# New slot schedule for the layer-1 banks and for the tail stages (pair groups, dense, layer 2, top MLP)

A Trainium2 kernel in raw Bass, reviewed for correctness before it was run.

## The reference

~~~python
import numpy as np
import jax
import jax.numpy as jnp
def _softmax(x, axis=-1):
    return jax.nn.softmax(x, axis=axis)
def _gelu(x):
    return jax.nn.gelu(x, approximate=True)
def _silu(x):
    return jax.nn.silu(x)
def _sigmoid(x):
    return jax.nn.sigmoid(x)
def _layernorm(x, axis=-1, eps=1e-05):
    m = jnp.mean(x, axis=axis, keepdims=True)
    v = jnp.var(x, axis=axis, keepdims=True)
    return (x - m) / jnp.sqrt(v + eps)
def _scatter_add(tgt, idx, src, axis=0):
    return tgt.at[idx].add(src)
def _segment_sum(src, seg, n):
    return jax.ops.segment_sum(src, seg, n)
kernel_name = 'mk_dlrm_tower_d1_rec_r8_a4d2d5'
def setup_inputs(seed: int=0):
    np.random.seed(seed)
    _w = jnp.asarray
    def _rec_inputs():
        import jax
        import jax.numpy as jnp
        _tk = jax.random.key(seed)
        dense_ctx = jax.random.normal(jax.random.fold_in(_tk, 190), (1024, 16), jnp.float32)
        ids = jnp.stack([jax.random.randint(jax.random.fold_in(_tk, 200 + f), (1024,), 0, v, jnp.int32) for f, v in enumerate([125000, 12500, 125000, 125000, 1250, 1000, 1250, 125000, 1000, 1250, 1000, 125000, 125000, 1000, 125000, 125000, 1250, 125000, 1000, 12500, 125000, 125000, 12500, 125000, 1250, 12500, 1000, 1000, 12500, 1000, 1250, 12500, 1250, 1000, 1000, 12500, 1000, 125000, 1250])], axis=1)
        tbl_0 = 0.05 * jax.random.normal(jax.random.fold_in(_tk, 500 + 0), (125000, 16), jnp.float32)
        tbl_1 = 0.05 * jax.random.normal(jax.random.fold_in(_tk, 500 + 1), (12500, 16), jnp.float32)
        tbl_2 = 0.05 * jax.random.normal(jax.random.fold_in(_tk, 500 + 2), (125000, 16), jnp.float32)
        tbl_3 = 0.05 * jax.random.normal(jax.random.fold_in(_tk, 500 + 3), (125000, 16), jnp.float32)
        tbl_4 = 0.05 * jax.random.normal(jax.random.fold_in(_tk, 500 + 4), (1250, 16), jnp.float32)
        tbl_5 = 0.05 * jax.random.normal(jax.random.fold_in(_tk, 500 + 5), (1000, 16), jnp.float32)
        tbl_6 = 0.05 * jax.random.normal(jax.random.fold_in(_tk, 500 + 6), (1250, 16), jnp.float32)
        tbl_7 = 0.05 * jax.random.normal(jax.random.fold_in(_tk, 500 + 7), (125000, 16), jnp.float32)
        tbl_8 = 0.05 * jax.random.normal(jax.random.fold_in(_tk, 500 + 8), (1000, 16), jnp.float32)
        tbl_9 = 0.05 * jax.random.normal(jax.random.fold_in(_tk, 500 + 9), (1250, 16), jnp.float32)
        tbl_10 = 0.05 * jax.random.normal(jax.random.fold_in(_tk, 500 + 10), (1000, 16), jnp.float32)
        tbl_11 = 0.05 * jax.random.normal(jax.random.fold_in(_tk, 500 + 11), (125000, 16), jnp.float32)
        tbl_12 = 0.05 * jax.random.normal(jax.random.fold_in(_tk, 500 + 12), (125000, 16), jnp.float32)
        tbl_13 = 0.05 * jax.random.normal(jax.random.fold_in(_tk, 500 + 13), (1000, 16), jnp.float32)
        tbl_14 = 0.05 * jax.random.normal(jax.random.fold_in(_tk, 500 + 14), (125000, 16), jnp.float32)
        tbl_15 = 0.05 * jax.random.normal(jax.random.fold_in(_tk, 500 + 15), (125000, 16), jnp.float32)
        tbl_16 = 0.05 * jax.random.normal(jax.random.fold_in(_tk, 500 + 16), (1250, 16), jnp.float32)
        tbl_17 = 0.05 * jax.random.normal(jax.random.fold_in(_tk, 500 + 17), (125000, 16), jnp.float32)
        tbl_18 = 0.05 * jax.random.normal(jax.random.fold_in(_tk, 500 + 18), (1000, 16), jnp.float32)
        tbl_19 = 0.05 * jax.random.normal(jax.random.fold_in(_tk, 500 + 19), (12500, 16), jnp.float32)
        tbl_20 = 0.05 * jax.random.normal(jax.random.fold_in(_tk, 500 + 20), (125000, 16), jnp.float32)
        tbl_21 = 0.05 * jax.random.normal(jax.random.fold_in(_tk, 500 + 21), (125000, 16), jnp.float32)
        tbl_22 = 0.05 * jax.random.normal(jax.random.fold_in(_tk, 500 + 22), (12500, 16), jnp.float32)
        tbl_23 = 0.05 * jax.random.normal(jax.random.fold_in(_tk, 500 + 23), (125000, 16), jnp.float32)
        tbl_24 = 0.05 * jax.random.normal(jax.random.fold_in(_tk, 500 + 24), (1250, 16), jnp.float32)
        tbl_25 = 0.05 * jax.random.normal(jax.random.fold_in(_tk, 500 + 25), (12500, 16), jnp.float32)
        tbl_26 = 0.05 * jax.random.normal(jax.random.fold_in(_tk, 500 + 26), (1000, 16), jnp.float32)
        tbl_27 = 0.05 * jax.random.normal(jax.random.fold_in(_tk, 500 + 27), (1000, 16), jnp.float32)
        tbl_28 = 0.05 * jax.random.normal(jax.random.fold_in(_tk, 500 + 28), (12500, 16), jnp.float32)
        tbl_29 = 0.05 * jax.random.normal(jax.random.fold_in(_tk, 500 + 29), (1000, 16), jnp.float32)
        tbl_30 = 0.05 * jax.random.normal(jax.random.fold_in(_tk, 500 + 30), (1250, 16), jnp.float32)
        tbl_31 = 0.05 * jax.random.normal(jax.random.fold_in(_tk, 500 + 31), (12500, 16), jnp.float32)
        tbl_32 = 0.05 * jax.random.normal(jax.random.fold_in(_tk, 500 + 32), (1250, 16), jnp.float32)
        tbl_33 = 0.05 * jax.random.normal(jax.random.fold_in(_tk, 500 + 33), (1000, 16), jnp.float32)
        tbl_34 = 0.05 * jax.random.normal(jax.random.fold_in(_tk, 500 + 34), (1000, 16), jnp.float32)
        tbl_35 = 0.05 * jax.random.normal(jax.random.fold_in(_tk, 500 + 35), (12500, 16), jnp.float32)
        tbl_36 = 0.05 * jax.random.normal(jax.random.fold_in(_tk, 500 + 36), (1000, 16), jnp.float32)
        tbl_37 = 0.05 * jax.random.normal(jax.random.fold_in(_tk, 500 + 37), (125000, 16), jnp.float32)
        tbl_38 = 0.05 * jax.random.normal(jax.random.fold_in(_tk, 500 + 38), (1250, 16), jnp.float32)
        _rk = jax.random.fold_in(_tk, 7)
        W_top1 = 0.05 * jax.random.normal(jax.random.fold_in(_tk, 801), (400, 512), jnp.float32)
        W_top2 = 0.0441942 * jax.random.normal(jax.random.fold_in(_tk, 802), (512, 256), jnp.float32)
        W_top3 = 0.0625 * jax.random.normal(jax.random.fold_in(_tk, 803), (256, 1), jnp.float32)
        b_top1 = jnp.zeros((512,), jnp.float32)
        b_top2 = jnp.zeros((256,), jnp.float32)
        return (dense_ctx, ids, tbl_0, tbl_1, tbl_2, tbl_3, tbl_4, tbl_5, tbl_6, tbl_7, tbl_8, tbl_9, tbl_10, tbl_11, tbl_12, tbl_13, tbl_14, tbl_15, tbl_16, tbl_17, tbl_18, tbl_19, tbl_20, tbl_21, tbl_22, tbl_23, tbl_24, tbl_25, tbl_26, tbl_27, tbl_28, tbl_29, tbl_30, tbl_31, tbl_32, tbl_33, tbl_34, tbl_35, tbl_36, tbl_37, tbl_38, W_top1, b_top1, W_top2, b_top2, W_top3)
    dense_ctx, ids, tbl_0, tbl_1, tbl_2, tbl_3, tbl_4, tbl_5, tbl_6, tbl_7, tbl_8, tbl_9, tbl_10, tbl_11, tbl_12, tbl_13, tbl_14, tbl_15, tbl_16, tbl_17, tbl_18, tbl_19, tbl_20, tbl_21, tbl_22, tbl_23, tbl_24, tbl_25, tbl_26, tbl_27, tbl_28, tbl_29, tbl_30, tbl_31, tbl_32, tbl_33, tbl_34, tbl_35, tbl_36, tbl_37, tbl_38, W_top1, b_top1, W_top2, b_top2, W_top3 = _rec_inputs()
    def _L0_rec_setup():
        import jax, jax.numpy as jnp
        import numpy as np
        B, F0, D = (512, 39, 16)
        CIN = [128, 128, 128]
        def _cin_layer(X0, Xi, W, b):
            H = W.shape[0]
            F0_, Fi = (X0.shape[1], Xi.shape[1])
            Wr = W.reshape(H, F0_, Fi)
            return jnp.einsum('hjk,bjd,bkd->bhd', Wr, X0, Xi) + b[None, :, None]
        key = jax.random.key(seed)
        ks = jax.random.split(key, 4)
        x = jax.random.normal(ks[0], (B, F0, D), dtype=jnp.float32)
        fields = [F0] + CIN
        inp = {'embedded_features': x}
        for i in range(len(CIN)):
            cin = F0 * fields[i]
            cout = fields[i + 1]
            kw = jax.random.fold_in(ks[1], i)
            inp[f'W{i}'] = jax.random.normal(kw, (cout, cin), dtype=jnp.float32) / np.sqrt(cin)
            inp[f'b{i}'] = jnp.zeros((cout,), dtype=jnp.float32)
        return inp
    _L0_rec_all = _L0_rec_setup()
    _L0_rec_in = {k: v for k, v in _L0_rec_all.items() if k in ('W0', 'b0', 'W1', 'b1', 'W2', 'b2')}
    del _L0_rec_all
    return {'dense_ctx': dense_ctx, 'ids': ids, 'tbl_0': tbl_0, 'tbl_1': tbl_1, 'tbl_2': tbl_2, 'tbl_3': tbl_3, 'tbl_4': tbl_4, 'tbl_5': tbl_5, 'tbl_6': tbl_6, 'tbl_7': tbl_7, 'tbl_8': tbl_8, 'tbl_9': tbl_9, 'tbl_10': tbl_10, 'tbl_11': tbl_11, 'tbl_12': tbl_12, 'tbl_13': tbl_13, 'tbl_14': tbl_14, 'tbl_15': tbl_15, 'tbl_16': tbl_16, 'tbl_17': tbl_17, 'tbl_18': tbl_18, 'tbl_19': tbl_19, 'tbl_20': tbl_20, 'tbl_21': tbl_21, 'tbl_22': tbl_22, 'tbl_23': tbl_23, 'tbl_24': tbl_24, 'tbl_25': tbl_25, 'tbl_26': tbl_26, 'tbl_27': tbl_27, 'tbl_28': tbl_28, 'tbl_29': tbl_29, 'tbl_30': tbl_30, 'tbl_31': tbl_31, 'tbl_32': tbl_32, 'tbl_33': tbl_33, 'tbl_34': tbl_34, 'tbl_35': tbl_35, 'tbl_36': tbl_36, 'tbl_37': tbl_37, 'tbl_38': tbl_38, 'W_top1': W_top1, 'b_top1': b_top1, 'W_top2': W_top2, 'b_top2': b_top2, 'W_top3': W_top3, 'L0_rec_W0': _L0_rec_in['W0'], 'L0_rec_b0': _L0_rec_in['b0'], 'L0_rec_W1': _L0_rec_in['W1'], 'L0_rec_b1': _L0_rec_in['b1'], 'L0_rec_W2': _L0_rec_in['W2'], 'L0_rec_b2': _L0_rec_in['b2']}
def reference(dense_ctx, ids, tbl_0, tbl_1, tbl_2, tbl_3, tbl_4, tbl_5, tbl_6, tbl_7, tbl_8, tbl_9, tbl_10, tbl_11, tbl_12, tbl_13, tbl_14, tbl_15, tbl_16, tbl_17, tbl_18, tbl_19, tbl_20, tbl_21, tbl_22, tbl_23, tbl_24, tbl_25, tbl_26, tbl_27, tbl_28, tbl_29, tbl_30, tbl_31, tbl_32, tbl_33, tbl_34, tbl_35, tbl_36, tbl_37, tbl_38, W_top1, b_top1, W_top2, b_top2, W_top3, L0_rec_W0, L0_rec_b0, L0_rec_W1, L0_rec_b1, L0_rec_W2, L0_rec_b2):
    import jax
    import jax.numpy as jnp
    def _L0_rec_ref(embedded_features, W0, b0, W1, b1, W2, b2):
        import jax, jax.numpy as jnp
        import numpy as np
        B, F0, D = (512, 39, 16)
        CIN = [128, 128, 128]
        def _cin_layer(X0, Xi, W, b):
            H = W.shape[0]
            F0_, Fi = (X0.shape[1], Xi.shape[1])
            Wr = W.reshape(H, F0_, Fi)
            return jnp.einsum('hjk,bjd,bkd->bhd', Wr, X0, Xi) + b[None, :, None]
        X0 = embedded_features
        Ws = [(W0, b0), (W1, b1), (W2, b2)]
        Xi = X0
        res = []
        for W, b in Ws:
            Xi = _cin_layer(X0, Xi, W, b)
            res.append(Xi.sum(axis=2))
        return jnp.concatenate(res, axis=1)
    e = jnp.stack([tbl_0[ids[:, 0]], tbl_1[ids[:, 1]], tbl_2[ids[:, 2]], tbl_3[ids[:, 3]], tbl_4[ids[:, 4]], tbl_5[ids[:, 5]], tbl_6[ids[:, 6]], tbl_7[ids[:, 7]], tbl_8[ids[:, 8]], tbl_9[ids[:, 9]], tbl_10[ids[:, 10]], tbl_11[ids[:, 11]], tbl_12[ids[:, 12]], tbl_13[ids[:, 13]], tbl_14[ids[:, 14]], tbl_15[ids[:, 15]], tbl_16[ids[:, 16]], tbl_17[ids[:, 17]], tbl_18[ids[:, 18]], tbl_19[ids[:, 19]], tbl_20[ids[:, 20]], tbl_21[ids[:, 21]], tbl_22[ids[:, 22]], tbl_23[ids[:, 23]], tbl_24[ids[:, 24]], tbl_25[ids[:, 25]], tbl_26[ids[:, 26]], tbl_27[ids[:, 27]], tbl_28[ids[:, 28]], tbl_29[ids[:, 29]], tbl_30[ids[:, 30]], tbl_31[ids[:, 31]], tbl_32[ids[:, 32]], tbl_33[ids[:, 33]], tbl_34[ids[:, 34]], tbl_35[ids[:, 35]], tbl_36[ids[:, 36]], tbl_37[ids[:, 37]], tbl_38[ids[:, 38]]], axis=1)
    z = _L0_rec_ref(e, L0_rec_W0, L0_rec_b0, L0_rec_W1, L0_rec_b1, L0_rec_W2, L0_rec_b2)
    z = z.reshape(z.shape[0], -1)
    h = jnp.concatenate([z, dense_ctx], axis=1)
    h = jnp.maximum(h @ W_top1 + b_top1, 0.0)
    h = jnp.maximum(h @ W_top2 + b_top2, 0.0)
    y = h @ W_top3
    return y
_drawn_inputs = setup_inputs
def setup_inputs(seed=0):
    import zlib
    import numpy as np
    out = dict(_drawn_inputs(seed))
    spreads = {'b_top1': (0.0, 0.1),
     'b_top2': (0.0, 0.1),
     'L0_rec_b0': (0.0, 0.1),
     'L0_rec_b1': (0.0, 0.1),
     'L0_rec_b2': (0.0, 0.1)}
    factors = {'tbl_0': 8.0,
     'tbl_1': 5.95,
     'tbl_2': 5.292,
     'tbl_3': 6.94,
     'tbl_4': 8.0,
     'tbl_5': 8.0,
     'tbl_6': 8.0,
     'tbl_7': 6.675,
     'tbl_8': 8.0,
     'tbl_9': 8.0,
     'tbl_10': 8.0,
     'tbl_11': 6.498,
     'tbl_12': 8.0,
     'tbl_13': 8.0,
     'tbl_14': 4.382,
     'tbl_15': 5.485,
     'tbl_16': 8.0,
     'tbl_17': 8.0,
     'tbl_18': 8.0,
     'tbl_19': 6.032,
     'tbl_20': 7.159,
     'tbl_21': 8.0,
     'tbl_22': 8.0,
     'tbl_23': 8.0,
     'tbl_24': 8.0,
     'tbl_25': 7.21,
     'tbl_26': 5.699,
     'tbl_27': 8.0,
     'tbl_28': 8.0,
     'tbl_29': 8.0,
     'tbl_30': 6.55,
     'tbl_31': 6.526,
     'tbl_32': 8.0,
     'tbl_33': 6.36,
     'tbl_34': 8.0,
     'tbl_35': 7.126,
     'tbl_36': 8.0,
     'tbl_37': 6.634,
     'tbl_38': 8.0,
     'L0_rec_W0': 3.266}
    for name, (base, spread) in spreads.items():
        noise = np.random.default_rng([zlib.crc32(name.encode()), seed]).standard_normal(out[name].shape)
        drawn = base * np.exp(spread * noise) if base else spread * noise
        out[name] = jnp.asarray(drawn.astype(out[name].dtype))
    for name, factor in factors.items():
        out[name] = (out[name] * factor).astype(out[name].dtype)
    return out
~~~

## The kernel before

This version passed the check below.

Parts that the change does not touch are left out, as marked.

~~~python
import concourse.bass as bass
from concourse import mybir
from contextlib import ExitStack
F32 = mybir.dt.float32
F32R = mybir.dt.float32r
I32 = mybir.dt.int32
ALU = mybir.AluOpType
ACT = mybir.ActivationFunctionType
AX = mybir.AxisListType
P = 128
B = 1024
F = 39
D = 16
H = 128
BT = B // P
DC = 4
CH = D // DC
SHIFTS = (F + 1) // 2
SPT = 3
T0 = -(-SHIFTS // SPT)
FX = F + SHIFTS - 1
JB = 4
NB = -(-F // JB)
BANK_ORDER = (0, 1, 2, 9, 3, 4, 5, 6, 7, 8)
ACT_STEPS = (1, 4, 6, 9)
DVE_STEPS = tuple(s for s in range(NB) if s not in ACT_STEPS)
NA, ND1 = len(ACT_STEPS), len(DVE_STEPS)
PROD_SLOTS = NA
P_SLOTS = 2
B_SLOTS = 4
X2_SLOTS = 2
NG = P // 8
JX = F + 1
GU = NG + 5
TOP1, TOP2, ND = 512, 256, 16
SLOTS = DC * NB
EVERY = 5
S_PAIR, S_HI, S_LO, S_MM = -4, -3, -2, 2
S_X1, S_XL = 34, 35
S_X0, S_X0_OUT = 28, (29, 35, 37)
S_FIELDS = 20
G_AT = {((20 + 4 * g) // SLOTS, (20 + 4 * g) % SLOTS): g for g in range(NG)}
DENSE_AT = (2, 4)
W2_AT = {(2, 11 + 2 * n): n for n in range(13)}
TOP1_AT, TOP2_AT, TOP3_AT = (3, 3), (3, 13), (3, 18)
DIAG_AT = {(2, 2 + 7 * r): r for r in range(4)}
DIAG_PARTS = (1, 3)
GATHERS = 3
EARLY = 5
EARLY_FIELDS = GATHERS * EARLY
def fields(k):
    return min(JB, F - JB * k)
MACS_TO = [sum(fields(BANK_ORDER[s]) for s in DVE_STEPS[:n + 1]) for n in range(ND1)]
MACS = MACS_TO[-1]
def due(c, s, start):
    for ahead in (1, 2):
        t, off = divmod(s - (ahead - 1) * SLOTS - start, EVERY)
        if off == 0 and 0 <= t < T0:
            return c + ahead, t
    return None
def transposed_bank_order():
    order = {}
    for c in range(CH):
        steps = [((S_PAIR + EVERY * t) % SLOTS, "pair", t) for t in range(T0)] + [(S_X0, "x0", 0)]
        steps += [(s, "diag", r) for (cc, s), r in DIAG_AT.items() if cc == c]
        for _, kind, n in sorted(steps):
            order[c, kind, n] = len(order)
    return order
TR_ORDER = transposed_bank_order()
TR_PER_ITER = len(TR_ORDER)
def cin_tower(nc, dense_ctx, ids, tables, W_top1, b_top1, W_top2, b_top2, W_top3,
              W0, b0, W1, b1, W2, b2, out):
    x0_dram = nc.dram_tensor("x0_scratch", (FX, DC * P), F32, kind="Internal").ap()
    x2_dram = nc.dram_tensor("x2_scratch", (P * D, H), F32, kind="Internal").ap()
    ctx = ExitStack()
    with ctx:
        def sb(name, shape, dt=F32):
            return ctx.enter_context(nc.sbuf_tensor(name, shape, dt))
        def pb(name):
            return ctx.enter_context(nc.psum_tensor(name, [P, 512], F32))
        def sem(name):
            return ctx.enter_context(nc.semaphore(name))
        ident = sb("ident", [P, P])
        mask = sb("mask", [P, 8])
        ids_sb = sb("ids_sb", [P, F], I32)
        e_land = sb("e_land", [P, F, D])
        e_tr = sb("e_tr", [P, D, F])
# ... lines 88 to 109 left out
        x2t = sb("x2t", [P, X2_SLOTS, H])
        x2g = sb("x2g", [P, NG, H])
        diag = sb("diag", [P, NG, 8, JX])
        gram = sb("gram", [P, JX, P])
        w1raw = gram[:, :, :].rearrange("p j b -> p (j b)")
        w2raw = diag[:, :, :, :].rearrange("p g b j -> p (g b j)")
        W0N = (FX + 1) * F
# ... lines 117 to 121 left out
        b2sum = sb("b2sum", [P, 1])
        bt1 = sb("bt1", [P, TOP1 // P])
        bt2 = sb("bt2", [P, TOP2 // P])
        wt1 = sb("wt1", [P, 3, TOP1])
        wt1d = sb("wt1d", [ND, TOP1])
        wt2 = sb("wt2", [P, TOP1 // P, TOP2])
        wt3 = sb("wt3", [P, TOP2 // P])
        z0T = sb("z0T", [P, P])
        z2T = sb("z2T", [P, P])
        dn = sb("dn", [P, ND])
        dnT = sb("dnT", [ND, P])
        h1T = sb("h1T", [P, TOP1 // P, P])
        h2T = sb("h2T", [P, TOP2 // P, P])
        y_sb = sb("y_sb", [1, P])
        yd = [pb("yd0"), pb("yd1")]
        ya = [pb("ya0"), pb("ya1")]
        tr = [pb("tr0"), pb("tr1")]
        l0 = pb("l0")
        tail = pb("tail")
        consts_done = sem("consts_done")
        w0_loaded = sem("w0_loaded")
# ... lines 143 to 165 left out
        x1_split = sem("x1_split")
        z0_done = sem("z0_done")
        yd_ready = sem("yd_ready")
        ya_ready = sem("ya_ready")
# ... lines 170 to 176 left out
        dense_loaded = sem("dense_loaded")
        tail_ready = sem("tail_ready")
        tail_done = sem("tail_done")
        y_free = sem("y_free")
        idle_banks = (tail, tr[0], tr[1], l0)
        block = ctx.enter_context(nc.Block())
        def wait(eng, s, value):
            if not isinstance(value, int) or value > 0:
                eng.wait_ge(s, value)
        def iterations(eng, body, ends=1):
# ... lines 187 to 189 left out
            for i in range(BT - ends, BT):
                body(i)
        def first(i):
            return isinstance(i, int) and i == 0
        def last(i):
            return isinstance(i, int) and i == BT - 1
        def more(i, n):
            return not isinstance(i, int) or i + n < BT
        def tr_bank(c, kind, n):
            return tr[(T0 + 3 + TR_ORDER[c, kind, n]) % 2]
# ... lines 200 to 204 left out
        def wait_tr_free(eng, i, c, kind, n):
# ... lines 206 to 209 left out
            if kk == "pair":
                of = cc + 1 if S_PAIR + EVERY * nn >= 0 else cc + 2
                wait(eng, pairs_split, i * (CH * T0) + (of * T0 + nn + 1))
            elif kk == "x0":
                wait(eng, x0_out, i * (3 * CH) + ((cc + 2) * 3 + 2))
            else:
                wait(eng, diag_made, i * 4 + nn + 1)
        def rows(t):
            return (min(SHIFTS, SPT * (t + 1)) - SPT * t) * F
        @block.sync
        def _(sp):
            def ahead_of_wait(*values):
                for v in values:
                    if not isinstance(v, int):
                        sp.lower_val(v)
                return values
# ... lines 226 to 237 left out
            with nc.allow_non_contiguous_dma(reason="biases and the last layer's weights, once"):
# ... lines 239 to 243 left out
                sp.dma_start(wt3[:, :], W_top3.rearrange("(m p) o -> p (m o)", p=P)).then_inc(small_loaded, 16)
            sp.dma_start(wt1[:, :, :], W_top1[0:3 * H, :].rearrange("(k p) n -> p k n", p=P)).then_inc(small_loaded, 16)
            sp.dma_start(wt1d[:, :], W_top1[3 * H:3 * H + ND, :]).then_inc(small_loaded, 16)
            sp.dma_start(wt2[:, :, :], W_top2.rearrange("(k p) n -> p k n", p=P)).then_inc(small_loaded, 16)
            sp.wait_ge(w0_summed, SHIFTS)
            sp.dma_start(w2raw[:, 0:F * H], W2).then_inc(w2_loaded, 16)
# ... lines 250 to 284 left out
            def body(i):
                if not first(i):
                    load_dense(i - 1)
                for u in range(D):
                    if u == D - EARLY - 1 and more(i, 2):
                        load_ids(i + 2)
                    c, dd = divmod(u, DC)
                    if dd < 2 and not (last(i) and c == CH - 1):
                        for t in ((4, 5), (6,))[dd]:
                            load_x0s(i, c + 1, t)
                    if dd == 2 and not (last(i) and c >= CH - 2):
                        store_x0(i, c + 2)
                        load_x0a(i, c + 2)
                        for t in range(B_SLOTS):
                            load_x0s(i, c + 2, t)
                    loads, tiles = ahead_of_wait(i * 16, i * D + u + 1)
                    if u == 0 and not first(i):
                        wait(sp, x2_loaded[0], loads)
                        wait(sp, x2_loaded[1], loads)
                    wait(sp, x2_ready, tiles)
                    sp.dma_start(x2_rows[:, u, :], x2t[:, u % X2_SLOTS, :]).then_inc(x2_stored[u % X2_SLOTS], 16)
                stores, uses = ahead_of_wait((i + 1) * (16 * D // X2_SLOTS), i * GU)
                for n in range(X2_SLOTS):
                    wait(sp, x2_stored[n], stores)
                if not first(i):
                    wait(sp, tail_done, uses)
                for n in range(2):
                    half = slice(n * NG // 2, (n + 1) * NG // 2)
                    sp.dma_start(x2g[:, half, :], x2_dram.rearrange("(g r) k -> r g k", r=P)[:, half, :])\
                        .then_inc(x2_loaded[n], 16)
                if not first(i):
                    store_y(i - 1)
            iterations(sp, body, ends=2)
            load_dense(BT - 1)
            sp.wait_ge(tail_done, BT * GU)
            store_y(BT - 1)
            sp.wait_ge(y_free, 16 * (BT + 1))
        @block.gpsimd
        def _(pool):
# ... lines 324 to 361 left out
            def body(i):
                for u in range(D):
# ... lines 364 to 370 left out
                    if more(i, 1):
                        for f in range(EARLY_FIELDS + u * GATHERS, min(EARLY_FIELDS + (u + 1) * GATHERS, F)):
                            gather(f)
                    finish_tile(i, u)
            iterations(pool, body, ends=2)
        @block.tensor
        def _(pe):
            pe.wait_ge(consts_done, 3)
            banks = yd + ya
            n = 0
            def transpose_weights(raw, cols, count):
                nonlocal n
                for g in range(0, count, 4):
                    if n >= 4:
                        if n - 4 < 2 + NB:
                            pe.wait_ge(w_lo, n - 3)
                        else:
                            pe.wait_ge(w_hi, n - 3)
                    for t in range(g, min(g + 4, count)):
                        m = cols(t)
                        ins = pe.transpose(banks[n % 4][0:m.stop - m.start, (t - g) * P:(t - g + 1) * P],
                                           raw[:, m], ident[:, :])
                    ins.then_inc(wtr, 1)
                    n += 1
            pe.wait_ge(w0_summed, SHIFTS)
            transpose_weights(w0s, lambda t: slice(SPT * F * t, SPT * F * t + rows(t)), T0)
            pe.wait_ge(w1_loaded, 16)
            transpose_weights(w1raw, lambda t: slice(H * t, H * t + H), F)
            pe.wait_ge(w2_loaded, 16)
            transpose_weights(w2raw, lambda t: slice(H * t, H * t + H), F)
            def x0_transpose_waits(i, c):
                wait_tr_free(pe, i, c - 2, "x0", 0)
# ... lines 403 to 406 left out
            def x0_transpose(c, bank):
                for d in range(DC):
                    ins = pe.transpose(bank[0:F, d * P:(d + 1) * P], e_tr[:, (c % CH) * DC + d, :], ident[:, :])
                ins.then_inc(x0_tr, 1)
            def layer0(i, c, t):
                q = i * CH + c
# ... lines 413 to 418 left out
                whi, wlo = w0hi[0:rows(t), t, :], w0lo[0:rows(t), t, :]
                pe.matmul(l0[:, :], lhsT=whi, rhs=hi, start=(t == 0), stop=False)
                pe.matmul(l0[:, :], lhsT=wlo, rhs=hi, start=False, stop=False)
                pe.matmul(l0[:, :], lhsT=whi, rhs=lo, start=False, stop=(t == T0 - 1)).then_inc(l0_mm, 1)
            def diag_transpose(i, r):
                bank = tr_bank(2, "diag", r)
                for g in range(4):
                    rows_bd = x0bd[:, (4 * r + g) * 8:(4 * r + g + 1) * 8, :].rearrange("p b d -> p (b d)")
                    ins = pe.transpose(bank[:, g * F:(g + 1) * F], rows_bd, ident[0:F, 0:F])
                ins.then_inc(diag_tr, 1)
            def layer1_bank(i, c, s):
                dd, step = divmod(s, NB)
                k, u = BANK_ORDER[step], c * DC + dd
                if s == 0:
                    wait(pe, x1_split, (i * CH + c) * 2 + 1)
                cols = slice(k * JB * H, (k * JB + fields(k)) * H)
                n = fields(k) * H
                if step in DVE_STEPS:
                    g = u * ND1 + DVE_STEPS.index(step)
                    uu, e = divmod(g - 2, ND1)
                    wait(pe, macs, i * (D * MACS) + (uu * MACS + MACS_TO[e]))
                    bank, ready = yd[g % 2], yd_ready
                else:
                    g = u * NA + ACT_STEPS.index(step)
                    wait(pe, prods_ready, i * (D * NA) + (g - 1))
                    bank, ready = ya[g % 2], ya_ready
                hi = x1hi[:, c, dd * P:(dd + 1) * P]
                lo = x1lo[:, c, dd * P:(dd + 1) * P]
                pe.matmul(bank[:, 0:n], lhsT=hi, rhs=w1hi[:, cols], start=True, stop=False)
                pe.matmul(bank[:, 0:n], lhsT=hi, rhs=w1lo[:, cols], start=False, stop=False)
                pe.matmul(bank[:, 0:n], lhsT=lo, rhs=w1hi[:, cols], start=False, stop=True).then_inc(ready, 1)
            def group(k, g, banks=(tail,)):
                if g % (NG // 2) == 0:
                    wait(pe, x2_loaded[2 * g // NG], (k + 1) * 16)
                if g == 0:
                    wait(pe, diag_made, (k + 1) * 4)
                    wait(pe, setup_done, 1)
                if g >= len(banks):
                    wait(pe, tail_done, k * GU + (g - len(banks) + 1))
                pe.matmul(banks[g % len(banks)][:, 0:8 * JX], lhsT=x2g[:, g, :],
                          rhs=diag[:, g, :, :].rearrange("p b j -> p (b j)"),
                          start=True, stop=True).then_inc(tail_ready, 1)
            def dense_transpose(k):
                wait(pe, dense_loaded, (k + 1) * 16)
                wait(pe, tail_done, k * GU + NG)
                pe.transpose(tail[0:ND, 0:P], dn[:, :], ident[:, :]).then_inc(tail_ready, 1)
            def layer2(k, n):
                if n == 0:
                    wait(pe, tail_done, k * GU + NG + 1)
                for j in range(3 * n, 3 * n + 3):
                    ins = pe.matmul(tail[:, 0:P], lhsT=w2T[:, j, :], rhs=gram[:, j, :],
                                    start=(j == 0), stop=(j == F - 1))
                if n == F // 3 - 1:
                    ins.then_inc(tail_ready, 1)
            def top1(k):
                wait(pe, z0_done, k + 1)
                wait(pe, tail_done, k * GU + NG + 2)
                for m in range(TOP1 // P):
                    cols = slice(m * P, (m + 1) * P)
                    pe.matmul(tail[:, cols], lhsT=wt1[:, 0, cols], rhs=z0T[:, :], start=True, stop=False)
                    pe.matmul(tail[:, cols], lhsT=wt1[:, 1, cols], rhs=gram[:, F, :], start=False, stop=False)
                    pe.matmul(tail[:, cols], lhsT=wt1[:, 2, cols], rhs=z2T[:, :], start=False, stop=False)
                    ins = pe.matmul(tail[:, cols], lhsT=wt1d[:, cols], rhs=dnT[:, :], start=False, stop=True)
                ins.then_inc(tail_ready, 1)
            def top2(k):
                wait(pe, tail_done, k * GU + NG + 3)
                for m in range(TOP2 // P):
                    cols = slice(m * P, (m + 1) * P)
                    for t in range(TOP1 // P):
                        ins = pe.matmul(tail[:, cols], lhsT=wt2[:, t, cols], rhs=h1T[:, t, :],
                                        start=(t == 0), stop=(t == TOP1 // P - 1))
                ins.then_inc(tail_ready, 1)
            def top3(k):
                wait(pe, tail_done, k * GU + NG + 4)
                for t in range(TOP2 // P):
                    ins = pe.matmul(tail[0:1, 0:P], lhsT=wt3[:, t:t + 1], rhs=h2T[:, t, :],
                                    start=(t == 0), stop=(t == TOP2 // P - 1))
                ins.then_inc(tail_ready, 1)
            def tail_steps(k, c, s, banks=(tail,)):
                if (c, s) in G_AT:
                    group(k, G_AT[c, s], banks)
                if (c, s) == DENSE_AT:
                    dense_transpose(k)
                if (c, s) in W2_AT:
                    layer2(k, W2_AT[c, s])
                if (c, s) == TOP1_AT:
                    top1(k)
                if (c, s) == TOP2_AT:
                    top2(k)
                if (c, s) == TOP3_AT:
                    top3(k)
            pe.wait_ge(w_lo, 2)
            pe.wait_ge(e_copied, 1)
            x0_transpose(0, tr[0])
            for t in range(T0):
                layer0(0, 0, t)
            pe.wait_ge(pairs_split, T0 - 1)
            x0_transpose(1, tr[0])
            pe.wait_ge(w_hi, n)
            pe.wait_ge(w_lo, 2 + NB)
            pe.wait_ge(small_loaded, 16 * 9)
            def body(i):
                for c in range(CH):
                    ahead = not (last(i) and c == CH - 1)
                    for s in range(SLOTS):
                        if s == S_X0 and not (last(i) and c >= CH - 2):
                            x0_transpose_waits(i, c + 2)
                        if due_here(i, c, s, S_MM):
                            layer0(i, *due(c, s, S_MM))
                        if (c, s) in DIAG_AT:
                            diag_transpose_waits(i, DIAG_AT[c, s])
                        if not first(i):
                            tail_steps(i - 1, c, s)
                        layer1_bank(i, c, s)
                        if s == S_X0 and not (last(i) and c >= CH - 2):
                            x0_transpose(c + 2, tr_bank(c, "x0", 0))
                        if (c, s) in DIAG_AT:
                            diag_transpose(i, DIAG_AT[c, s])
            iterations(pe, body)
            for c in range(CH):
                for s in range(SLOTS):
                    tail_steps(BT - 1, c, s, idle_banks)
        @block.scalar
        def _(act):
            banks = yd + ya
            act.wait_ge(wtr, 1)
            act.activation(w0hi[:, 0:4, :], banks[0][0:SPT * F, :].rearrange("p (t h) -> p t h", h=H),
                           ACT.Copy).then_inc(w_hi, 1)
            act.wait_ge(wtr, 2)
            short = T0 - 1
            act.activation(w0hi[:, 4:short, :], banks[1][0:SPT * F, 0:(short - 4) * P].rearrange("p (t h) -> p t h", h=H),
# ... lines 550 to 553 left out
                act.wait_ge(gathered, (b + 1) * (16 * F))
                act.activation(e_tr[:, :, :], e_land[:, :, :].rearrange("p f d -> p d f"), ACT.Copy).then_inc(e_copied, 1)
            def weights():
                n = 2
                for g in range(NB):
                    m = fields(g) * H
                    act.wait_ge(wtr, n + 1)
                    act.activation(w1hi[:, g * JB * H:g * JB * H + m], banks[n % 4][:, 0:m], ACT.Copy).then_inc(w_hi, 1)
                    n += 1
                for g in range(NB):
                    act.wait_ge(wtr, n + 1)
                    act.activation(w2T[:, g * JB:g * JB + fields(g), :],
                                   banks[n % 4][:, 0:fields(g) * H].rearrange("p (t h) -> p t h", h=H), ACT.Copy)\
                        .then_inc(w_hi, 1)
                    n += 1
                act.wait_ge(small_loaded, 16 * 9)
                act.activation(b2sum[:, :], b2c[:, :], ACT.Copy, scale=float(D)).then_inc(w_hi, 1)
            def x0_copies(i, c, part, bank):
                cc = c % CH
                if part == 0:
                    wait(act, x0_tr, i * CH + (c + 1))
                    wait(act, x0_stored, i * (32 * CH) + c * 32)
                    act.activation(x0c[:, :], bank[0:F, :], ACT.Copy).then_inc(x0_out, 1)
                elif part == 1:
                    if c == CH:
                        wait(act, diag_tr, (i + 1) * 4)
                    act.activation(x0bd[:, :, cc * DC:(cc + 1) * DC].rearrange("p b d -> p d b"),
                                   bank[0:F, :].rearrange("p (d b) -> p d b", b=P), ACT.Copy).then_inc(x0_out, 1)
                else:
                    wait(act, macs, (i * CH + c - CH + 1) * (DC * MACS) if not first(i) or c >= CH else 0)
                    act.activation(e_sc[:, cc * DC:(cc + 1) * DC, :], e_tr[:, cc * DC:(cc + 1) * DC, :],
                                   ACT.Copy).then_inc(x0_out, 1)
            def pair_copy(i, c, t, bank):
                wait(act, pairs_made, (i * CH + c) * T0 + (t + 1))
                wait(act, l0_mm, (i * CH + c) * T0 + (t - P_SLOTS + 1))
                act.activation(pairs_hi[0:rows(t), (c * T0 + t) % P_SLOTS, :], bank[0:rows(t), :], ACT.Copy)\
                    .then_inc(pairs_rounded, 1)
            def diag_blocks(i, r, part):
                if part == 0:
                    wait(act, diag_tr, i * 4 + (r + 1))
                    if r == 0 and first(i):
                        wait(act, setup_done, 1)
                    elif r == 0:
                        wait(act, tail_ready, (i - 1) * GU + NG)
                x0 = tr_bank(2, "diag", r)[:, 0:4 * F].rearrange("p (g j) -> p g j", j=F)
                for b in range(4 * part, 4 * part + 4):
                    ins = act.activation(diag[:, 4 * r:4 * r + 4, b, 0:F], x0, ACT.Copy, scale=mask[:, b:b + 1])
                if part == 1:
                    ins.then_inc(diag_made, 1)
            def x1_copies(i, c):
                q = i * CH + c
                wait(act, l0_mm, (q + 1) * T0)
                wait(act, x1_split, q * 2)
                act.activation(x1f[:, :], l0[:, :], ACT.Identity, bias=b0c[:, :]).then_inc(x1_out, 1)
                wait(act, ya_ready, (q - CH + 1) * (DC * NA))
                act.activation(x1hi[:, c % CH, :], l0[:, :], ACT.Identity, bias=b0c[:, :]).then_inc(x1_out, 1)
            def layer1_bank(i, c, s):
                dd, step = divmod(s, NB)
                k, u, e = BANK_ORDER[step], c * DC + dd, ACT_STEPS.index(step)
                g = u * NA + e
                if dd == 0 and e == 0:
                    wait(act, x0_out, (i * CH + c + 1) * 3)
                wait(act, ya_ready, i * (D * NA) + (g + 1))
                wait(act, prods_added, i * (D * (NA - 1)) + ((u - 1) * (NA - 1) + max(e, 1)))
                for j in range(fields(k)):
                    ins = act.activation(prods[:, e, j * H:(j + 1) * H], ya[g % 2][:, j * H:(j + 1) * H],
                                         ACT.Copy, scale=e_sc[:, u, k * JB + j:k * JB + j + 1])
                ins.then_inc(prods_ready, 1)
            def tail_steps(k, c, s, banks=(tail,)):
                if (c, s - 1) in G_AT:
                    g = G_AT[c, s - 1]
                    wait(act, tail_ready, k * GU + g + 1)
                    act.activation(gram[:, :, 8 * g:8 * g + 8],
                                   banks[g % len(banks)][:, 0:8 * JX].rearrange("p (b j) -> p j b", j=JX), ACT.Copy).then_inc(tail_done, 1)
                if (c, s - 1) == DENSE_AT:
                    wait(act, tail_ready, k * GU + NG + 1)
                    act.activation(dnT[:, :], tail[0:ND, 0:P], ACT.Copy).then_inc(tail_done, 1)
                if (c, s - 2) == max(W2_AT):
                    wait(act, tail_ready, k * GU + NG + 2)
                    act.activation(z2T[:, :], tail[:, 0:P], ACT.Identity, bias=b2sum[:, :]).then_inc(tail_done, 1)
                if (c, s - 2) == TOP1_AT:
                    wait(act, tail_ready, k * GU + NG + 3)
                    for m in range(TOP1 // P):
                        ins = act.activation(h1T[:, m, :], tail[:, m * P:(m + 1) * P], ACT.Relu, bias=bt1[:, m:m + 1])
                    ins.then_inc(tail_done, 1)
                if (c, s - 1) == TOP2_AT:
                    wait(act, tail_ready, k * GU + NG + 4)
                    for m in range(TOP2 // P):
                        ins = act.activation(h2T[:, m, :], tail[:, m * P:(m + 1) * P], ACT.Relu, bias=bt2[:, m:m + 1])
                    ins.then_inc(tail_done, 1)
                if (c, s - 1) == TOP3_AT:
                    wait(act, tail_ready, k * GU + NG + 5)
                    wait(act, y_free, (k + 1) * 16)
                    act.activation(y_sb[:, :], tail[0:1, 0:P], ACT.Copy).then_inc(tail_done, 1)
            weights()
            copy_fields(0)
            for part in range(3):
                x0_copies(0, 0, part, tr[0])
            for t in range(T0):
                pair_copy(0, 0, t, tr[(1 + t) % 2])
            x0_copies(0, 1, 0, tr[0])
            x1_copies(0, 0)
            for part in (1, 2):
                x0_copies(0, 1, part, tr[0])
            pair_copy(0, 1, 0, tr[1])
            def body(i):
                for c in range(CH):
                    ahead = not (last(i) and c == CH - 1)
                    for s in range(SLOTS):
                        if s in S_X0_OUT and not (last(i) and c >= CH - 2):
                            x0_copies(i, c + 2, S_X0_OUT.index(s), tr_bank(c, "x0", 0))
                        if ahead and s == S_X1:
                            x1_copies(i, c + 1)
                        if due_here(i, c, s, S_HI):
                            cc, t = due(c, s, S_HI)
                            pair_copy(i, cc, t, tr_bank(pair_step(cc, t), "pair", t))
                        for part, after in enumerate(DIAG_PARTS):
                            if (c, s - after) in DIAG_AT:
                                diag_blocks(i, DIAG_AT[c, s - after], part)
                        if c == 2 and s == S_FIELDS and not last(i):
                            wait(act, x0_tr, (i + 1) * CH)
                            wait(act, x0_out, (i + 1) * (CH * 3))
                            copy_fields(i + 1)
                        if not first(i):
                            tail_steps(i - 1, c, s)
                        if s % NB in ACT_STEPS:
                            layer1_bank(i, c, s)
            iterations(act, body)
            for c in range(CH):
                for s in range(SLOTS):
                    tail_steps(BT - 1, c, s, idle_banks)
        @block.vector
        def _(dve):
# ... lines 687 to 708 left out
            for n, (t, count) in enumerate(((0, 4), (4, T0 - 5), (T0 - 1, 1))):
                bank, at = (banks[0], 0) if n == 0 else (banks[1], t - 4)
                dve.wait_ge(w_hi, min(n, 1) + 1)
                r = rows(t)
                ins = dve.tensor_tensor(w0lo[0:r, t:t + count, :],
                                        bank[0:r, at * P:(at + count) * P].rearrange("p (t h) -> p t h", h=H),
                                        w0hi[0:r, t:t + count, :].bitcast(F32), ALU.subtract)
                if n != 1:
                    ins.then_inc(w_lo, 1)
            for g in range(NB):
                dve.wait_ge(w_hi, 2 + g + 1)
                cols = slice(g * JB * H, (g * JB + fields(g)) * H)
                dve.tensor_tensor(w1lo[:, cols], banks[(2 + g) % 4][:, 0:fields(g) * H],
                                  w1hi[:, cols].bitcast(F32), ALU.subtract).then_inc(w_lo, 1)
            dve.wait_ge(consts_done, 5)
            dve.wait_ge(wtr, 2 + 2 * NB)
            dve.tensor_copy(diag[:, :, :, F], mask[:, :].rearrange("p (o b) -> p o b", o=1).to_broadcast([P, NG, 8]))\
                .then_inc(setup_done, 1)
            def pair_remainder(i, c, t, bank):
# ... lines 728 to 731 left out
            def x1_remainder(i, c):
                q = i * CH + c
                wait(dve, x1_out, (q + 1) * 2)
                dve.scalar_tensor_tensor(x1lo[:, c % CH, :], l0[:, :], b0c[:, :], x1hi[:, c % CH, :].bitcast(F32),
                                         ALU.add, ALU.subtract).then_inc(x1_split, 1)
                wait(dve, z0_done, i + (c // CH))
                dve.tensor_reduce(z0part[:, c % CH, :], x1f[:, :].rearrange("p (d b) -> p b d", b=P),
                                  AX.X, ALU.add).then_inc(x1_split, 1)
            def z0_total(i):
                if not first(i):
                    wait(dve, tail_ready, (i - 1) * GU + NG + 3)
                wait(dve, x1_split, (i + 1) * (2 * CH))
                dve.tensor_reduce(z0T[:, :], z0part[:, :, :].rearrange("p c b -> p b c"), AX.X, ALU.add)\
                    .then_inc(z0_done, 1)
            def layer1_bank(i, c, s):
                dd, step = divmod(s, NB)
                k, u, e = BANK_ORDER[step], c * DC + dd, DVE_STEPS.index(step)
                g = u * ND1 + e
                if s == 0:
                    wait(dve, x0_out, (i * CH + c + 1) * 3)
                wait(dve, yd_ready, i * (D * ND1) + (g + 1))
                if e == 0:
                    wait(dve, folded, i * (2 * D) + 2 * (u - 1))
                for j in range(fields(k)):
                    m = MACS_TO[e] - fields(k) + j
                    a = acc[:, u % 2, m % 2, :]
                    y = yd[g % 2][:, j * H:(j + 1) * H]
                    x = e_sc[:, u, k * JB + j:k * JB + j + 1]
                    if m == 0:
                        ins = dve.scalar_tensor_tensor(a, y, x, b1rep[:, :], ALU.mult, ALU.add)
                    elif m == 1:
                        ins = dve.tensor_scalar(a, y, x, None, ALU.mult)
                    else:
                        wait(dve, macs, i * (D * MACS) + (u * MACS + m - 1))
                        ins = dve.scalar_tensor_tensor(a, y, x, a, ALU.mult, ALU.add)
                    ins.then_inc(macs, 1)
            for t in range(T0):
                pair_products(0, 0, t, tr[(1 + t) % 2])
                if t >= 1:
                    pair_remainder(0, 0, t - 1, tr[t % 2])
            pair_remainder(0, 0, T0 - 1, tr[T0 % 2])
            x1_remainder(0, 0)
            pair_products(0, 1, 0, tr[1])
            pair_remainder(0, 1, 0, tr[1])
            def body(i):
                for c in range(CH):
                    ahead = not (last(i) and c == CH - 1)
                    for s in range(SLOTS):
                        if due_here(i, c, s, S_PAIR):
                            cc, t = due(c, s, S_PAIR)
                            pair_products(i, cc, t, tr_bank(c, "pair", t))
                        if due_here(i, c, s, S_LO):
                            cc, t = due(c, s, S_LO)
                            pair_remainder(i, cc, t, tr_bank(pair_step(cc, t), "pair", t))
                        if (c, s) == (3, 14):
                            z0_total(i)
                        if ahead and s == S_XL:
                            x1_remainder(i, c + 1)
                        if s % NB in DVE_STEPS:
                            layer1_bank(i, c, s)
            iterations(dve, body)
def kernel(**inputs):
    import numpy as _np
    import concourse.bacc as _bacc
    from concourse import mybir as _mybir
    from concourse.bass_utils import run_bass_kernel_spmd as _run
    nc = _bacc.Bacc("TRN2", target_bir_lowering=False, num_devices=1)
    arrays, aps = {}, {}
    for name, value in inputs.items():
        a = _np.ascontiguousarray(value)
        arrays[f"in_{name}"] = a
        aps[name] = nc.dram_tensor(f"in_{name}", a.shape, _mybir.dt.from_np(a.dtype), kind="ExternalInput").ap()
    out = nc.dram_tensor("out_y", (B, 1), F32, kind="ExternalOutput").ap()
    cin_tower(nc, aps["dense_ctx"], aps["ids"], [aps[f"tbl_{f}"] for f in range(F)],
              aps["W_top1"], aps["b_top1"], aps["W_top2"], aps["b_top2"], aps["W_top3"],
              aps["L0_rec_W0"], aps["L0_rec_b0"], aps["L0_rec_W1"], aps["L0_rec_b1"],
              aps["L0_rec_W2"], aps["L0_rec_b2"], out)
    r = _run(nc, [arrays], core_ids=[0])
    return r.results[0]["out_y"]
~~~

## The change

The change evens out the tensor engine's extra work per slot. The sixteen tail groups are placed five slots apart, layer 2 goes in parts of five fields, and the first two top layers are cut into one output block per slot instead of one burst. The short bank 9 moves to step 1 and the ScalarE steps become 2, 4, 7 and 9, so that tail work falls beside suitable layer-1 steps. The rewrite of `diag` now waits per quarter for the groups that read it, and `z0_total` moves later to follow the later top layer.

~~~diff
--- before.py
+++ after.py
@@ -20,10 +20,10 @@
 T0 = -(-SHIFTS // SPT)
 FX = F + SHIFTS - 1
 JB = 4
 NB = -(-F // JB)
-BANK_ORDER = (0, 1, 2, 9, 3, 4, 5, 6, 7, 8)
-ACT_STEPS = (1, 4, 6, 9)
+BANK_ORDER = (0, 9, 1, 2, 3, 4, 5, 6, 7, 8)
+ACT_STEPS = (2, 4, 7, 9)
 DVE_STEPS = tuple(s for s in range(NB) if s not in ACT_STEPS)
 NA, ND1 = len(ACT_STEPS), len(DVE_STEPS)
 PROD_SLOTS = NA
 P_SLOTS = 2
@@ -38,12 +38,16 @@
 S_PAIR, S_HI, S_LO, S_MM = -4, -3, -2, 2
 S_X1, S_XL = 34, 35
 S_X0, S_X0_OUT = 28, (29, 35, 37)
 S_FIELDS = 20
-G_AT = {((20 + 4 * g) // SLOTS, (20 + 4 * g) % SLOTS): g for g in range(NG)}
-DENSE_AT = (2, 4)
-W2_AT = {(2, 11 + 2 * n): n for n in range(13)}
-TOP1_AT, TOP2_AT, TOP3_AT = (3, 3), (3, 13), (3, 18)
+G_AT = {divmod(19 + 5 * g, SLOTS): g for g in range(NG)}
+DENSE_AT = (2, 16)
+W2_PART = 5
+W2_AT = {divmod(2 * SLOTS + 19 + 5 * n, SLOTS): n for n in range(-(-F // W2_PART))}
+TOP1_AT = {(3, 19): 0, (3, 21): 1, (3, 24): 2, (3, 26): 3}
+TOP2_AT = {(3, 31): 0, (3, 34): 1}
+TOP3_AT = (3, 37)
+S_Z0 = (3, 34)
 DIAG_AT = {(2, 2 + 7 * r): r for r in range(4)}
 DIAG_PARTS = (1, 3)
 GATHERS = 3
 EARLY = 5
@@ -464,31 +468,33 @@
                 pe.transpose(tail[0:ND, 0:P], dn[:, :], ident[:, :]).then_inc(tail_ready, 1)
             def layer2(k, n):
                 if n == 0:
                     wait(pe, tail_done, k * GU + NG + 1)
-                for j in range(3 * n, 3 * n + 3):
+                for j in range(W2_PART * n, min(W2_PART * (n + 1), F)):
                     ins = pe.matmul(tail[:, 0:P], lhsT=w2T[:, j, :], rhs=gram[:, j, :],
                                     start=(j == 0), stop=(j == F - 1))
-                if n == F // 3 - 1:
+                if n == len(W2_AT) - 1:
                     ins.then_inc(tail_ready, 1)
-            def top1(k):
-                wait(pe, z0_done, k + 1)
-                wait(pe, tail_done, k * GU + NG + 2)
-                for m in range(TOP1 // P):
-                    cols = slice(m * P, (m + 1) * P)
-                    pe.matmul(tail[:, cols], lhsT=wt1[:, 0, cols], rhs=z0T[:, :], start=True, stop=False)
-                    pe.matmul(tail[:, cols], lhsT=wt1[:, 1, cols], rhs=gram[:, F, :], start=False, stop=False)
-                    pe.matmul(tail[:, cols], lhsT=wt1[:, 2, cols], rhs=z2T[:, :], start=False, stop=False)
-                    ins = pe.matmul(tail[:, cols], lhsT=wt1d[:, cols], rhs=dnT[:, :], start=False, stop=True)
-                ins.then_inc(tail_ready, 1)
-            def top2(k):
-                wait(pe, tail_done, k * GU + NG + 3)
-                for m in range(TOP2 // P):
-                    cols = slice(m * P, (m + 1) * P)
-                    for t in range(TOP1 // P):
-                        ins = pe.matmul(tail[:, cols], lhsT=wt2[:, t, cols], rhs=h1T[:, t, :],
-                                        start=(t == 0), stop=(t == TOP1 // P - 1))
-                ins.then_inc(tail_ready, 1)
+            def top1(k, m):
+                if m == 0:
+                    wait(pe, z0_done, k + 1)
+                    wait(pe, tail_done, k * GU + NG + 2)
+                cols = slice(m * P, (m + 1) * P)
+                pe.matmul(tail[:, cols], lhsT=wt1[:, 0, cols], rhs=z0T[:, :], start=True, stop=False)
+                pe.matmul(tail[:, cols], lhsT=wt1[:, 1, cols], rhs=gram[:, F, :], start=False, stop=False)
+                pe.matmul(tail[:, cols], lhsT=wt1[:, 2, cols], rhs=z2T[:, :], start=False, stop=False)
+                ins = pe.matmul(tail[:, cols], lhsT=wt1d[:, cols], rhs=dnT[:, :], start=False, stop=True)
+                if m == TOP1 // P - 1:
+                    ins.then_inc(tail_ready, 1)
+            def top2(k, m):
+                if m == 0:
+                    wait(pe, tail_done, k * GU + NG + 3)
+                cols = slice(m * P, (m + 1) * P)
+                for t in range(TOP1 // P):
+                    ins = pe.matmul(tail[:, cols], lhsT=wt2[:, t, cols], rhs=h1T[:, t, :],
+                                    start=(t == 0), stop=(t == TOP1 // P - 1))
+                if m == TOP2 // P - 1:
+                    ins.then_inc(tail_ready, 1)
             def top3(k):
                 wait(pe, tail_done, k * GU + NG + 4)
                 for t in range(TOP2 // P):
                     ins = pe.matmul(tail[0:1, 0:P], lhsT=wt3[:, t:t + 1], rhs=h2T[:, t, :],
@@ -500,12 +506,12 @@
                 if (c, s) == DENSE_AT:
                     dense_transpose(k)
                 if (c, s) in W2_AT:
                     layer2(k, W2_AT[c, s])
-                if (c, s) == TOP1_AT:
-                    top1(k)
-                if (c, s) == TOP2_AT:
-                    top2(k)
+                if (c, s) in TOP1_AT:
+                    top1(k, TOP1_AT[c, s])
+                if (c, s) in TOP2_AT:
+                    top2(k, TOP2_AT[c, s])
                 if (c, s) == TOP3_AT:
                     top3(k)
             pe.wait_ge(w_lo, 2)
             pe.wait_ge(e_copied, 1)
@@ -592,10 +598,10 @@
                 if part == 0:
                     wait(act, diag_tr, i * 4 + (r + 1))
                     if r == 0 and first(i):
                         wait(act, setup_done, 1)
-                    elif r == 0:
-                        wait(act, tail_ready, (i - 1) * GU + NG)
+                    if not first(i):
+                        wait(act, tail_ready, (i - 1) * GU + 4 * (r + 1))
                 x0 = tr_bank(2, "diag", r)[:, 0:4 * F].rearrange("p (g j) -> p g j", j=F)
                 for b in range(4 * part, 4 * part + 4):
                     ins = act.activation(diag[:, 4 * r:4 * r + 4, b, 0:F], x0, ACT.Copy, scale=mask[:, b:b + 1])
                 if part == 1:
@@ -630,14 +636,14 @@
                     act.activation(dnT[:, :], tail[0:ND, 0:P], ACT.Copy).then_inc(tail_done, 1)
                 if (c, s - 2) == max(W2_AT):
                     wait(act, tail_ready, k * GU + NG + 2)
                     act.activation(z2T[:, :], tail[:, 0:P], ACT.Identity, bias=b2sum[:, :]).then_inc(tail_done, 1)
-                if (c, s - 2) == TOP1_AT:
+                if (c, s - 2) == max(TOP1_AT):
                     wait(act, tail_ready, k * GU + NG + 3)
                     for m in range(TOP1 // P):
                         ins = act.activation(h1T[:, m, :], tail[:, m * P:(m + 1) * P], ACT.Relu, bias=bt1[:, m:m + 1])
                     ins.then_inc(tail_done, 1)
-                if (c, s - 1) == TOP2_AT:
+                if (c, s - 1) == max(TOP2_AT):
                     wait(act, tail_ready, k * GU + NG + 4)
                     for m in range(TOP2 // P):
                         ins = act.activation(h2T[:, m, :], tail[:, m * P:(m + 1) * P], ACT.Relu, bias=bt2[:, m:m + 1])
                     ins.then_inc(tail_done, 1)
@@ -782,9 +788,9 @@
                             pair_products(i, cc, t, tr_bank(c, "pair", t))
                         if due_here(i, c, s, S_LO):
                             cc, t = due(c, s, S_LO)
                             pair_remainder(i, cc, t, tr_bank(pair_step(cc, t), "pair", t))
-                        if (c, s) == (3, 14):
+                        if (c, s) == S_Z0:
                             z0_total(i)
                         if ahead and s == S_XL:
                             x1_remainder(i, c + 1)
                         if s % NB in DVE_STEPS:
~~~

## The check

The check is the build for the chip, then a run in the instruction-level simulator with its race detector on. The run must end, and the outputs must be finite and agree with the reference within bounds. The ways it can end:

A. it passes
B. a data race: two accesses to the same memory (SBUF, PSUM or DRAM) that nothing orders, a PSUM bank conflict among them
C. a semaphore race: a wait that different increments can meet, or an increment or clear that is not ordered with a wait and can change what the wait sees
D. deadlock or hang: instructions wait on each other for ever, whether the build finds the cycle, the simulator stops, or the run times out
E. NaN or inf turns up in an output or on the way
F. wrong values: finite, but they differ from the reference by more than the check allows
G. a read of memory that was never written or still holds another tile's data, or an access out of bounds
H. the build refuses the kernel: no space, an operand or instruction that the hardware rules do not allow, or a check of the builder such as low-precision accumulation
I. the chip stops the program with an error

## The review, before the run

**Layer-1 order.** `ACT_STEPS = (2, 4, 7, 9)` selects banks 1, 3, 6, 8, all with four fields. The VectorE steps 0, 1, 3, 5, 6, 8 select banks 0, 9, 2, 4, 5, 7. `MACS_TO` is therefore [4, 7, 11, 15, 19, 23], and MACS stays 23. For bank 9, `m` runs 4..6, so the two accumulators are still started at m = 0 and m = 1 in the first bank. The last step of a chunk is still a ScalarE step, so the `ya_ready` wait before `x1hi` is rewritten still covers the whole chunk. Safe.

**`diag` rewrite.** Quarter r now waits for `(i - 1) * GU + 4 * (r + 1)`, which means groups 4r..4r+3 have been read. The last group is at (2, 14), and quarter 3 is rewritten from (2, 24). Safe.

**Layer 2 and top layers.** `W2_AT` has 8 parts, (2, 19) to (3, 14), covering 39 fields; the last part increments `tail_ready`. ScalarE drains it at (3, 16). Top1 ends at (3, 26) and drains at (3, 28). Top2 ends at (3, 34) and drains at 35. Top3 is at 37 and drains at 38. Each stage increments `tail_ready` once, and its blocks use disjoint columns one after another. Safe in themselves.

**`z0_total` at (3, 34).** It comes before `x1_remainder(i, 4)` at slot 35, which waits for `z0_done`. It waits for top1 of the previous tile, issued at (3, 26). No cycle.

**The `tail` bank between groups.** This is the doubtful place. PE issues group g when `(c, s) in G_AT`. ScalarE drains it when `(c, s - 1) in G_AT`, with `s` in `range(SLOTS)`, that is 0..39, and the same `c`. Every key must therefore have s ≤ 38.

The old keys were multiples of 4, at most 36. The new `divmod(19 + 5 * g, SLOTS)` gives:
- g = 0..4: (0, 19), (0, 24), (0, 29), (0, 34), (0, 39)
- g = 5..12: (1, 4), (1, 9), …, (1, 34), (1, 39)
- g = 13..15: (2, 4), (2, 9), (2, 14)

Group 4 sits at (0, 39), and its drain would need c = 0, s = 40. At c = 1, s = 0 the test looks up (1, -1), which is no key. Group 4 is never copied to `gram` and its `tail_done` increment never happens. Group 12 at (1, 39) has the same defect.

**Counts in the second trip (i = 1, k = 0).**
- ScalarE drains groups 0..3, so `tail_done` = 4.
- PE runs group 4 at (0, 39): its wait is for 4, which is met, and `tail_ready` becomes 5.
- At (1, 4) PE reaches group 5. `wait(pe, tail_done, k * GU + (g - len(banks) + 1))` asks for 5, and the value stays 4.
- This wait stands before `layer1_bank(i, c, s)` for that slot, so the bank of step 4 is never issued.
- ScalarE at (1, 4) waits in its own `layer1_bank` for `ya_ready` of that bank. Had it passed, slot 5 would ask for `tail_ready` 6 against 5.
- VectorE then starves on `yd_ready` at slot 5.

Only ScalarE's `tail_steps` increments `tail_done`, so nothing can release PE. The first trip skips `tail_steps`, so it runs normally. The missing `gram` columns would also spoil values, but the run stops before anything reads them.

**Others.** Group 0 has no `tail_done` wait of its own, but `x2_loaded` is ordered behind `tail_done` on the sync queue, as before. No shapes, dtypes or buffer sizes change, so nothing new stands for the build to refuse. Before the hang, `tail` is written only after ScalarE's drain, so no earlier race is visible there.

The least trusted place is `G_AT` against the drain test `(c, s - 1) in G_AT`.

Chances: A 2, B 1, C 1, D 93, E 0, F 1, G 1, H 1, I 0.

Forecast: D.

## The result

The version deadlocked.

~~~text
DeadlockException: Deadlock detected!
simulate(): machine quiescent with 9 timeline(s) still parked — deadlock:
  core 0 I-1464: parked on SemWait { wait: SyncWait { sync_type: semaphore, id: 133, ant_name: Some("prods_ready"), wait_mode: sem_ge_reg, wait_value: None, wait_reg: Some("Pool_tmp_1461") }, receive_overhead_ns: 8 }
  core 0 I-308: parked on SemWait { wait: SyncWait { sync_type: semaphore, id: 136, ant_name: Some("x2_ready"), wait_mode: sem_ge_reg, wait_value: None, wait_reg: Some("SP_tmp_305") }, receive_overhead_ns: 0 }
  core 0 I-3959: parked on DeviceAcquire { device: Engine { engine: PE, component: WAIT_STAGE }, role: OTHER, parts: DeviceParts { mask: 65535, mode: 0 } }
  core 0 I-3959: parked on SemWait { wait: SyncWait { sync_type: semaphore, id: 143, ant_name: Some("tail_done"), wait_mode: sem_ge_reg, wait_value: None, wait_reg: Some("PE_tmp_3956") }, receive_overhead_ns: 29 }
  core 0 I-3961: parked on DeviceAcquire { device: Engine { engine: PE, component: WAIT_STAGE }, role: OTHER, parts: DeviceParts { mask: 65535, mode: 0 } }
  core 0 I-6880: parked on SemWait { wait: SyncWait { sync_type: semaphore, id: 131, ant_name: Some("ya_ready"), wait_mode: sem_ge_reg, wait_value: None, wait_reg: Some("Activation_tmp_6877") }, receive_overhead_ns: 4 }
  core 0 I-9902: parked on SemWait { wait: SyncWait { sync_type: semaphore, id: 130, ant_name: Some("yd_ready"), wait_mode: sem_ge_reg, wait_value: None, wait_reg: Some("DVE_tmp_9898") }, receive_overhead_ns: 11 }
  Core 0: PE waits for ACT, ACT waits for PE.
  The program has branches, so an instruction said to be still to come may never run.
  Core 0: PE is stuck at I-3959 (Matmult, kernel.py:462): tail_done (Sem143) is 4 and must be >= 5. ACT I-6722 (Activation, kernel.py:632) adds 1 on each pass of its loop, and ACT is stuck in that loop at I-6880; 56 more instructions would add to it.
  Core 0: ACT is stuck at I-6880 (EventSemaphore, just before kernel.py:625): ya_ready (Sem131) is 81 and must be >= 82. PE I-3618 (Matmult, kernel.py:453) adds 1 on each pass of its loop, and PE is stuck in that loop at I-3959; 127 more instructions would add to it.
  Core 0: SP is stuck at I-308 (DMACopy, kernel.py:309): x2_ready (Sem136) is 20 and must be >= 21. PL I-1324 (TensorTensor, kernel.py:365) adds 1 on each pass of its loop, and PL is stuck in that loop at I-1464; 47 more instructions would add to it.
[cut]
~~~

## The repair

A later version passed the same check. Against the failing version:

~~~diff
--- before.py
+++ after.py
@@ -620,20 +620,21 @@
                 if dd == 0 and e == 0:
                     wait(act, x0_out, (i * CH + c + 1) * 3)
                 wait(act, ya_ready, i * (D * NA) + (g + 1))
                 wait(act, prods_added, i * (D * (NA - 1)) + ((u - 1) * (NA - 1) + max(e, 1)))
                 for j in range(fields(k)):
                     ins = act.activation(prods[:, e, j * H:(j + 1) * H], ya[g % 2][:, j * H:(j + 1) * H],
                                          ACT.Copy, scale=e_sc[:, u, k * JB + j:k * JB + j + 1])
                 ins.then_inc(prods_ready, 1)
             def tail_steps(k, c, s, banks=(tail,)):
-                if (c, s - 1) in G_AT:
-                    g = G_AT[c, s - 1]
+                before = divmod(c * SLOTS + s - 1, SLOTS)
+                if before in G_AT:
+                    g = G_AT[before]
                     wait(act, tail_ready, k * GU + g + 1)
                     act.activation(gram[:, :, 8 * g:8 * g + 8],
                                    banks[g % len(banks)][:, 0:8 * JX].rearrange("p (b j) -> p j b", j=JX), ACT.Copy).then_inc(tail_done, 1)
                 if (c, s - 1) == DENSE_AT:
                     wait(act, tail_ready, k * GU + NG + 1)
                     act.activation(dnT[:, :], tail[0:ND, 0:P], ACT.Copy).then_inc(tail_done, 1)
                 if (c, s - 2) == max(W2_AT):
                     wait(act, tail_ready, k * GU + NG + 2)
                     act.activation(z2T[:, :], tail[:, 0:P], ACT.Identity, bias=b2sum[:, :]).then_inc(tail_done, 1)
~~~

## Why

The fault lies between the new `G_AT` and a drain test that the change left as it was. PE starts a tail group when `(c, s) in G_AT`. ScalarE copies it out one slot later through `if (c, s - 1) in G_AT:`. That test holds `c` fixed, and `s` runs over `range(SLOTS)`, that is 0..39. A key with s = 39 would need slot 40 of the same chunk, which never comes. At slot 0 of the next chunk the test looks up `(c, -1)`, which is no key.

The old table gave only multiples of 4, at most 36. The new line `G_AT = {divmod(19 + 5 * g, SLOTS): g for g in range(NG)}` puts group 4 at 39 = (0, 39) and group 12 at 79 = (1, 39). Neither is ever drained, so two of the `tail_done` increments in each tail pass do not exist.

The trip follows from the message. ScalarE wants `ya_ready` at 82, and its wait is `i * (D * NA) + (g + 1)` with D * NA = 64. So i = 1 and g = 17, which is u = 4, e = 1: chunk 1, slot 4. The tail belongs to k = 0.

By then ScalarE has drained groups 0 to 3, so `tail_done` is 4. Group 4 asked for 4 and was issued at (0, 39). Its drain did not happen at (1, 0).

The two streams then stand as follows.
- PE at (1, 4) calls `tail_steps` before `layer1_bank`. Group 5 asks for `k * GU + (g - len(banks) + 1)` = 5 and finds 4. The step-4 bank, which would raise `ya_ready` from 81 to 82, comes after this wait.
- ScalarE at (1, 4) finds no group to drain, since (1, 3) is no key, and waits in `layer1_bank` for `ya_ready` 82. Its next `tail_done` increment is the drain of group 5 at (1, 5), which comes after this wait.

So PE waits for ScalarE and ScalarE for PE, as the tool says. The "56 more instructions" that it counts cannot help, because ScalarE cannot reach one. The code shows a second block behind the first: the drain at (1, 5) wants `tail_ready` 6, while PE has issued only groups 0 to 4.

The other parked engines are downstream. VectorE waits on `yd_ready` for later banks. The gpsimd engine waits on `prods_ready`. The sync engine wants `x2_ready` 21, which is tile u = 4 of trip 1.

The first trip skips `tail_steps` through `if not first(i):`, so it ran without trouble.

The repair is `before = divmod(c * SLOTS + s - 1, SLOTS)`, with the test and the index taken from `before`. At (1, 0) it gives (0, 39), so group 4 is drained. At (2, 0) it gives (1, 39), so group 12 is drained. At (0, 0) it gives (-1, 39), which is no key. Both increments return and stand before PE's next group, at (1, 4) and (2, 4).

This is a cure. The copies to `gram` columns 32..39 and 96..103 come back together with the counts. The other drains need no such step: they fall at (2, 17), (3, 16), (3, 28), (3, 35) and (3, 38). No other line of the shown repair changes.

Since the later version passed with only this difference, the new bank order, the split top layers and the per-quarter `diag` wait did not cause the failure. What the output would have been with the two copies missing but the counts satisfied was not run.

## On a chip

It would hang on a chip too: by the code, PE and ScalarE each wait on a semaphore that only the other can raise, and neither is a rule of the checker alone. The Trainium skill, "Debugging Trainium Hangs", lists unsatisfiable semaphore waits among the causes of kernel hangs; no chip run is shown.

## The review in hindsight

The review was right in letter, place and numbers. The deciding step was to read the drain test over the range of `s` and state a bound on the table: "Every key must therefore have s ≤ 38." It then worked out the new keys chunk by chunk, with the end of each chunk written out, which exposed (0, 39) and (1, 39).

It carried the count into the second trip: `tail_done` 4 against 5 at (1, 4), with PE's wait standing before the bank that ScalarE needs. The tool reports the same two values, and its `ya_ready` figure resolves to the same slot. It also noted that the drain at slot 5 would have been blocked on `tail_ready`, so that getting past the first wait would not have helped.

No real flaw shows in the steps that the result can test.

## What to carry to other kernels

When a schedule table gets new positions, find every place that looks the table up with an offset, such as `(c, s - 1)`, and list all the new keys against the range of the loop. A key closer to the end of a row than the offset loses its partner unless the offset is taken over the flat index, and at the end of the last row even that does not bring it back within the pass. Then count the increments per pass: a handler that never fires takes its semaphore increment with it, and that can show up as a hang at a later wait on that semaphore, here one group later. Where other increments can fill the count, the wait may pass too early instead.
